# A change to a kernel

A Trainium2 kernel in raw Bass. Each change is traced through the code before it is run; then its result is given, and at the end why.

## The inputs

From the reference program:

~~~python
kernel_name = 'mk_early_fusion_embed_d1_tok_img768_r4_4d7ee8'
~~~

The reference program's inputs, by name, type and shape:

~~~text
x: float32 [16, 3, 224, 224]
x_txt: int32 [16, 512]
L0_tok_W: float32 [768, 192]
L0_tok_b: float32 [192]
L0_tok_cls: float32 [1, 192]
L0_tok_pos_embed: float32 [1, 197, 192]
L0_txt_basin_coords: float32 [32000, 64]
L0_txt_proj_w: float32 [192, 64]
L0_txt_norm_w: float32 [192]
L0_attn_w_key: float32 [512, 192]
L0_attn_w_value: float32 [512, 192]
L0_attn_w_query: float32 [512, 192]
L0_attn_w_gate: float32 [8, 192]
L0_attn_w_out: float32 [192, 512]
L0_ffn_router_w: float32 [192, 8]
L0_ffn_w_gate: float32 [8, 192, 192]
L0_ffn_w_up: float32 [8, 192, 192]
L0_ffn_w_down: float32 [8, 192, 192]
L0_ffn_ws_gate: float32 [192, 768]
L0_ffn_ws_up: float32 [192, 768]
L0_ffn_ws_down: float32 [768, 192]
L0_ffn_sg_w: float32 [192, 1]
L0_ffn_sg_b: float32 [1]
~~~

## The kernel

This version passes the check below. Parts that the changes do not touch are left out, as marked.

~~~python
import concourse.bass as bass
from concourse import mybir
from contextlib import ExitStack
F32 = mybir.dt.float32
F32R = mybir.dt.float32r
BF16 = mybir.dt.bfloat16
I32 = mybir.dt.int32
U32 = mybir.dt.uint32
ACT = mybir.ActivationFunctionType
ALU = mybir.AluOpType
AX = mybir.AxisListType
P = 128
B, T, D = 16, 709, 192
# ... lines 14 to 17 left out
STEP = 16
NCH = -(-T // STEP)
TPAD = NCH * STEP
# ... lines 21 to 27 left out
DECAY, WRITE = 0.95, 0.1
# ... lines 29 to 31 left out
        last = nc.tensor.matmul(out, lhsT, rhs, start=start and n == 0, stop=stop and n == len(pairs) - 1)
    return last
def pipeline(eng, n, ring, stages, peel=1, turn=None):
    for s in range(ring * peel):
        for lag, body in stages:
            if s >= lag:
                body(s - lag, (s - lag) % ring, (s - lag) // ring)
    with eng.Fori(peel, n // ring) as i:
        if turn:
            turn(i)
        for u in range(ring):
            for lag, body in stages:
                body(ring * i + u - lag, (u - lag) % ring, i + (u - lag) // ring)
    for s in range(n, n + max(lag for lag, _ in stages)):
        for lag, body in stages:
            if s - lag < n:
                body(s - lag, (s - lag) % ring, (s - lag) // ring)
# ... lines 49 to 52 left out
def prepare(nc, I, scratch, W, C):
# ... lines 54 to 56 left out
    with ctx:
# ... lines 58 to 61 left out
        def sem(name):
            sems.append(nc.alloc_semaphore(name))
            return sems[-1]
# ... lines 65 to 164 left out
        def _(sp):
# ... lines 166 to 190 left out
            pipeline(sp, B, 2, [(0, images)])
# ... lines 192 to 197 left out
        def _(pool):
# ... lines 199 to 232 left out
            pipeline(pool, B, 2, [(3, rms_inverse), (0, gather)], peel=2)
        @block.scalar
        def _(act):
# ... lines 236 to 249 left out
            def lead(n):
                hi, cols = pieces[n][1][0], pieces[n][2]
                act.wait_ge(s_raw[n % 2], raw_count[n + 1][n % 2])
                nc.scalar.activation(hi[:, cols], raw[n % 2][:, 0:cols.stop - cols.start], ACT.Copy).then_inc(s_hi, 1)
# ... lines 254 to 256 left out
            def leads(c, b, r):
                if isinstance(c, int) and 2 * c < len(pieces) - 1:
                    lead(2 * c)
                    lead(2 * c + 1)
            def basin_columns(c, b, r):
                act.wait_ge(s_bT, done2(c))
                act.wait_ge(s_emb, free2(c))
                nc.scalar.activation(basinT[b][:, :, :], ps_tT[b][:, 0:2 * P].rearrange("p (j n) -> p j n", j=2), ACT.Copy).then_inc(s_bTc, 1)
# ... lines 265 to 279 left out
            pipeline(act, B, 2, [(4, store_text), (1, basin_columns), (1, store_patches), (2, squares), (0, leads)], peel=2)
            lead(len(pieces) - 1)
        @block.vector
        def _(dve):
# ... lines 284 to 320 left out
            def rests(c, b, r):
                if isinstance(c, int) and 2 * c < len(pieces) - 1:
# ... lines 323 to 341 left out
            pipeline(dve, B, 2, [(3, stage_text), (0, stage_patches), (0, rests), (2, mean_square)], peel=2)
            rest(len(pieces) - 1)
        @block.tensor
        def _(pe):
# ... lines 346 to 382 left out
            pipeline(pe, B, 2, [(1, basin_transposes), (0, patches), (2, embed)])
    nc.clear_and_free_semaphores(sems)
    nc.all_engine_barrier()
def attention_tables(nc, I, scratch, C):
# ... lines 387 to 394 left out
    with ctx:
# ... lines 396 to 399 left out
        def sem(name):
            sems.append(nc.alloc_semaphore(name))
            return sems[-1]
# ... lines 403 to 449 left out
        def _(sp):
# ... lines 451 to 467 left out
            sp.dma_start(dst[DA:D, c0:NCH, :], kqT_b[DB:P, 0:TPAD - c0 * STEP, :].rearrange("d (c s) h -> d c (s h)", s=STEP)).then_inc(s_tab, 16)
# ... lines 469 to 475 left out
        def _(act):
            act.wait_ge(s_wTp, 1)
            for n, wT in enumerate((wkT[0], wkT[1], wvT[0], wvT[1])):
                r = DA if n % 2 == 0 else DB
                nc.scalar.activation(wT[:, :, :], ps[n][0:r, :].rearrange("p (m n) -> p m n", m=4), ACT.Copy).then_inc(s_wT, 1)
            for n in range(2):
                nc.scalar.activation(woT[:, 2 * n:2 * n + 2, :], ps[4 + n][:, 0:2 * D].rearrange("p (m n) -> p m n", m=2), ACT.Copy).then_inc(s_wT, 1)
            nc.scalar.activation(wgT[0][:, :], ps[6][0:DA, 0:NH], ACT.Copy).then_inc(s_wT, 1)
            nc.scalar.activation(wgT[1][:, :], ps[6][0:DB, NH:2 * NH], ACT.Copy).then_inc(s_wT, 1)
# ... lines 485 to 488 left out
            for m in range(4):
                for t in range(2):
                    for n, (a, b) in enumerate(SPLIT):
# ... lines 492 to 494 left out
                        nc.scalar.activation(kvT[:, t, a:b], ps[2 * t + n][:, 0:b - a], ACT.Copy).then_inc(s_kvc, 1)
                for h in (2 * m, 2 * m + 1):
                    for j in range(0, PER, 2):
                        bank = ps[4 + (PER * h + j) % 4]
                        act.wait_ge(s_bank, PER * h + j + 1)
                        if j < 4:
                            a, b = SPLIT[j // 2]
                            nc.scalar.activation(kqT_a[:, a:b, h], bank[:, 0:b - a], ACT.Copy).then_inc(s_evA, 1)
                        else:
# ... lines 504 to 506 left out
                            nc.scalar.activation(rows[0:n, k, 0:D], bank[0:n, 0:D], ACT.Copy)
                            nc.scalar.activation(rows[0:n, k, D:2 * D], bank[0:n, D:2 * D], ACT.Copy, scale=gscale[0:n, k, h:h + 1]).then_inc(s_evA, 1)
# ... lines 509 to 566 left out
                for k, n in enumerate(BLK):
                    bank, c = ps[2 * half + k // 4], k % 4 * P
                    last = nc.tensor.transpose(bank[0:b - a, c:c + n], h0[0:n, k, a:b], ident[0:n, 0:n])
            last.then_inc(s_x0Tp, 1)
            pe.wait_ge(s_x0T, 1)
            for k, n in enumerate(BLK):
                last = mm(nc, ps[4][0:n, k * NH:(k + 1) * NH], [(x0T[q][:, k * P:k * P + n], wgT[q][:, :]) for q in range(2)])
            last.then_inc(s_gl, 1)
            pe.wait_ge(s_gt, 2)
            for m in range(4):
                for t, wT in enumerate((wkT, wvT)):
                    for n, (a, b) in enumerate(SPLIT):
                        if m:
                            pe.wait_ge(s_kvc, 4 * m - 3 + 2 * t + n)
                        mm(nc, ps[2 * t + n][:, 0:b - a], [(wT[q][:, m, :], x0T[q][:, a:b]) for q in range(2)]).then_inc(s_kv, 1)
                pe.wait_ge(s_kvc, 4 * m + 4)
                for h in (2 * m, 2 * m + 1):
                    r = slice(h % 2 * DK, (h % 2 + 1) * DK)
                    for j in range(PER):
                        n = PER * h + j
                        bank = ps[4 + n % 4]
                        if n >= 4:
                            pe.wait_ge(s_evA if j % 2 == 0 else s_evD, (n - 4) // 2 + 1)
                        if j < 4:
                            a, b = SPLIT[j // 2]
                            if j % 2 == 0:
                                out, wcols = bank[:, 0:b - a], slice(0, DA)
                            else:
                                out, wcols = bank[DB * (j // 2):DB * (j // 2) + DB, 0:b - a], slice(DA, D)
                            last = nc.tensor.matmul(out, wq[r, m, wcols], kvT[r, 0, a:b], start=True, stop=True)
                        else:
                            k, s = j - 4, BLK[j - 4]
                            nc.tensor.matmul(bank[0:s, 0:D], kvT[r, 0, k * P:k * P + s], wq[r, m, :], start=True, stop=True)
                            last = nc.tensor.matmul(bank[0:s, D:2 * D], kvT[r, 1, k * P:k * P + s], woT[r, m, :], start=True, stop=True)
                        last.then_inc(s_bank, 1)
    nc.clear_and_free_semaphores(sems)
    nc.all_engine_barrier()
RING = 3
def done(c):
    return c + 1 + RING
def free(c):
    return c + 1
def tokens(nc, I, scratch, C, W):
    ctx = ExitStack()
    sems = []
    with ctx:
        def sb(name, shape, dt=F32):
            return ctx.enter_context(nc.sbuf_tensor(name, shape, dt))
        def ring(name, shape, dt=F32):
            return [sb(f"{name}_{n}", shape, dt) for n in range(RING)]
        def pb(name, shape, dt=F32):
            return ctx.enter_context(nc.psum_tensor(name, shape, dt))
        def sem(name):
            sems.append(nc.alloc_semaphore(name))
            return sems[-1]
        h = ring("h", [P, 2, D])
        x1 = ring("x1", [P, 2, D])
# ... lines 624 to 629 stand in the diff
        rs1 = ring("rs1", [P, 2])
        st2 = ring("st2", [P, 2, 6])
        mv2 = ring("mv2", [P, 2, 2])
        ve2 = ring("ve2", [P, 2])
        rs2 = ring("rs2", [P, 2])
        x1a = ring("x1a", [DA, 2 * P])
        x1b = ring("x1b", [DB, 2 * P])
        x2a = ring("x2a", [DA, 2 * P])
        x2b = ring("x2b", [DB, 2 * P])
        kqa = ring("kqa", [DA, P])
        kqb = ring("kqb", [DB, P])
        kqvo = ring("kqvo", [P, 2 * D])
        sc = ring("sc", [P, 2 * P])
        Ma = ring("Ma", [DA, D])
        Mb = ring("Mb", [DB, D])
        Msa = ring("Msa", [DA, D])
        Msb = ring("Msb", [DB, D])
        lg = ring("lg", [P, 2, NE + 1])
        mx = ring("mx", [P, 2, 8])
        ix = ring("ix", [P, 2, 8], U32)
        ixf = ring("ixf", [P, 2, 2])
        oh = ring("oh", [P, 4, NE])
        ohs = ring("ohs", [P, 2, NE], BF16)
        ld = ring("ld", [P, NE], BF16)
        pb8 = ring("pb8", [P, 2, NE])
        prod = ring("prod", [P, 4, NE])
        slf = ring("slf", [P, 4])
        slu = ring("slu", [P, 4], U32)
        ps_x1, ps_sc, ps_o, ps_m, ps_x2, ps_lg, ps_pos = [pb(n, [P, 512]) for n in
                                                          ("ps_x1", "ps_sc", "ps_o", "ps_m", "ps_x2", "ps_lg", "ps_pos")]
        s_h_in = [sem(f"h_in{n}") for n in range(RING)]
        s_k_in = [sem(f"k_in{n}") for n in range(RING)]
        s_h2_out = [sem(f"h2_out{n}") for n in range(RING)]
        s_x2T_out = [sem(f"x2T_out{n}") for n in range(RING)]
        s_scat = [sem(f"scattered{n}") for n in range(RING)]
        s_init = sem("init")
        s_apart_dve, s_apart_pool = sem("apart_dve"), sem("apart_pool")
        s_st1, s_ag1, s_ve1, s_rs1 = sem("stats1"), sem("aggr1"), sem("var1"), sem("rstd1")
        s_x1, s_hx = sem("x1"), sem("hx")
        s_x1Tp, s_x1T = sem("x1T_product"), sem("x1T")
        s_scp, s_sc = sem("score_product"), sem("scores")
        s_om, s_mp = sem("attention_product"), sem("write_product")
# ... lines 672 to 678 stand in the diff
        s_oh, s_ohs = sem("onehot"), sem("onehot_sum")
        s_ld = sem("load_done")
        s_posp, s_pb8, s_prod, s_slf, s_slot = sem("pos_product"), sem("pos_base"), sem("pos_chosen"), sem("slot_float"), sem("slot")
        block = ctx.enter_context(nc.Block())
        ident = C["ident"]
        c16 = DECAY ** STEP
        hb = scratch["hbuf"]
        def at(dram, c):
            return dram[bass.ds(c, 1)].rearrange("c a b -> (c a) b")
        @block.sync
        def _(sp):
            def loads(c, b, r):
                sp.wait_ge(s_hx, free(c))
                src = hb[bass.ds(c * STEP, STEP), :, :].rearrange("t (k a) d -> (t k) (a d)", a=2)
                sp.dma_start(h[b][:, :, :].rearrange("p a d -> p (a d)"), src).then_inc(s_h_in[b], 16)
            def tables(c, b, r):
                sp.wait_ge(s_om, free(c))
                sp.dma_start(kqa[b][:, :], at(scratch["kqT"], c)[0:DA, :]).then_inc(s_k_in[b], 16)
                sp.dma_start(kqb[b][:, :], at(scratch["kqT"], c)[DA:D, :]).then_inc(s_k_in[b], 16)
                src = scratch["kqvo"][bass.ds(c * STEP, STEP), :, :].rearrange("s h d -> (s h) d")
                sp.dma_start(kqvo[b][:, :], src).then_inc(s_k_in[b], 16)
            def stores(c, b, r):
                sp.wait_ge(s_h2, done(c))
                sp.dma_start(at(scratch["h2"], c), h2[b][:, :, :].rearrange("p a d -> p (a d)")).then_inc(s_h2_out[b], 16)
                sp.wait_ge(s_x2T, done(c))
                sp.dma_start(at(scratch["x2T"], c)[0:DA, :], x2a[b][:, :]).then_inc(s_x2T_out[b], 16)
                sp.dma_start(at(scratch["x2T"], c)[DA:D, :], x2b[b][:, :]).then_inc(s_x2T_out[b], 16)
            for b in range(RING):
                sp.sem_inc(s_h2_out[b], 16)
                sp.sem_inc(s_x2T_out[b], 32)
            pipeline(sp, NCH, RING, [(0, loads), (6, stores), (1, tables)], peel=2)
            for b in range(RING):
                sp.wait_ge(s_h2_out[b], 16 * (NCH // RING) + 16)
                sp.wait_ge(s_x2T_out[b], 32 * (NCH // RING) + 32)
        @block.gpsimd
        def _(pool):
            for s in (s_rs1, s_rs2):
                pool.sem_inc(s, RING)
            pool.wait_ge(s_init, 1)
            def norm1(c, b, r):
                pool.wait_ge(s_ve1, done(c))
                nc.gpsimd.tensor_tensor(rs1[b][:, :], ve1[b][:, :], C["neghalf"][:, 0:2], ALU.pow).then_inc(s_rs1, 1)
            def norm2(c, b, r):
                pool.wait_ge(s_ve2, done(c))
# ... lines 723 to 738 stand in the diff
                act.wait_ge(s_M, done(c - 1))
                nc.scalar.activation(Msa[b][:, :], Ma[b][:, :], ACT.Copy, scale=c16)
                nc.scalar.activation(Msb[b][:, :], Mb[b][:, :], ACT.Copy, scale=c16).then_inc(s_Ms, 1)
            def x2_columns(c, b, r):
                act.wait_ge(s_x2Tp, done(c))
# ... lines 744 to 755 stand in the diff
            nc.vector.memset(Mb[0][:, :], 0.0)
            nc.vector.memset(ld[0][:, :], 0.0).then_inc(s_init, 1)
            dve.wait_ge(s_init, 1)
            for s in (s_st1, s_ag1, s_ve1, s_x1, s_hx, s_sc, s_M, s_h2, s_st2, s_ag2, s_ve2, s_x2, s_lg, s_mx, s_ix,
                      s_ixf, s_oh, s_ohs, s_ld, s_pb8, s_prod, s_slf, s_slot):
                dve.sem_inc(s, RING)
            def stats1(c, b, r):
                dve.wait_ge(s_h_in[b], 16 * r + 16)
                nc.vector.bn_stats(st1[b][:, 0, :], h[b][:, 0, :])
                nc.vector.bn_stats(st1[b][:, 1, :], h[b][:, 1, :]).then_inc(s_st1, 1)
                dve.wait_ge(s_st1, done(c))
                dve.sem_inc(s_apart_dve, 1)
                nc.vector.bn_aggr(mv1[b][:, 0, :], st1[b][:, 0, :])
                nc.vector.bn_aggr(mv1[b][:, 1, :], st1[b][:, 1, :]).then_inc(s_ag1, 1)
                dve.wait_ge(s_ag1, done(c))
                nc.vector.tensor_scalar(ve1[b][:, :], mv1[b][:, :, 1], LN_EPS, None, ALU.add).then_inc(s_ve1, 1)
            def normed1(c, b, r):
                dve.wait_ge(s_rs1, done(c))
                for half in range(2):
                    last = nc.vector.tensor_scalar(x1[b][:, half, :], h[b][:, half, :], mv1[b][:, half, 0:1],
                                                   rs1[b][:, half:half + 1], ALU.subtract, ALU.mult)
                last.then_inc(s_x1, 1)
                dve.wait_ge(s_x1, done(c))
                nc.vector.tensor_tensor(hx[b][:, :, :], h[b][:, :, :], x1[b][:, :, :], ALU.add).then_inc(s_hx, 1)
            def masked(c, b, r):
                dve.wait_ge(s_scp, done(c))
                nc.vector.tensor_tensor(sc[b][:, :], ps_sc[:, 0:2 * P], C["maskf"][:, :, :, :].rearrange("p a s b -> p (a s b)"),
                                        ALU.mult).then_inc(s_sc, 1)
            def state(c, b, r):
                dve.wait_ge(s_mp, done(c))
                dve.wait_ge(s_Ms, done(c))
                dve.wait_ge(s_om, done(c - 2))
                n = (b + 1) % RING
                nc.vector.scalar_tensor_tensor(out=Ma[n][:, :], in0=ps_m[:, 0:D], scalar=c16, in1=Msa[b][:, :],
                                               op0=ALU.mult, op1=ALU.add)
                nc.vector.scalar_tensor_tensor(out=Mb[n][:, :], in0=ps_m[0:DB, D:2 * D], scalar=c16, in1=Msb[b][:, :],
                                               op0=ALU.mult, op1=ALU.add).then_inc(s_M, 1)
            def residual(c, b, r):
                dve.wait_ge(s_om, done(c))
                dve.wait_ge(s_h2_out[b], 16 * r + 16)
                nc.vector.scalar_tensor_tensor(out=h2[b][:, :, :], in0=ps_o[:, 0:2 * D].rearrange("p (a d) -> p a d", a=2),
                                               scalar=C["decay"][:, 0:1], in1=hx[b][:, :, :],
                                               op0=ALU.mult, op1=ALU.add).then_inc(s_h2, 1)
                dve.wait_ge(s_h2, done(c))
                nc.vector.bn_stats(st2[b][:, 0, :], h2[b][:, 0, :])
                nc.vector.bn_stats(st2[b][:, 1, :], h2[b][:, 1, :]).then_inc(s_st2, 1)
                dve.wait_ge(s_st2, done(c))
                dve.sem_inc(s_apart_dve, 1)
                nc.vector.bn_aggr(mv2[b][:, 0, :], st2[b][:, 0, :])
                nc.vector.bn_aggr(mv2[b][:, 1, :], st2[b][:, 1, :]).then_inc(s_ag2, 1)
                dve.wait_ge(s_ag2, done(c))
                nc.vector.tensor_scalar(ve2[b][:, :], mv2[b][:, :, 1], LN_EPS, None, ALU.add).then_inc(s_ve2, 1)
            def choose(c, b, r):
                dve.wait_ge(s_lgp, done(c))
                nc.vector.tensor_copy(lg[b][:, :, :], ps_lg[:, 0:2 * (NE + 1)].rearrange("p (a e) -> p a e", a=2)).then_inc(s_lg, 1)
                dve.wait_ge(s_lg, done(c))
                dve.sem_inc(s_apart_dve, 1)
                nc.vector.max(mx[b][:, 0, :], lg[b][:, 0, 0:NE])
                nc.vector.max(mx[b][:, 1, :], lg[b][:, 1, 0:NE]).then_inc(s_mx, 1)
                dve.wait_ge(s_mx, done(c))
                dve.sem_inc(s_apart_dve, 1)
                nc.vector.max_index(ix[b][:, 0, :], mx[b][:, 0, :], lg[b][:, 0, 0:NE])
                nc.vector.max_index(ix[b][:, 1, :], mx[b][:, 1, :], lg[b][:, 1, 0:NE]).then_inc(s_ix, 1)
                nc.vector.tensor_tensor(C["pre"][:, bass.ds(2 * c, 2), 0:1], mx[b][:, :, 0:1], mx[b][:, :, 1:2], ALU.subtract)
                nc.vector.tensor_scalar(C["pre"][:, bass.ds(2 * c, 2), 1:2], lg[b][:, :, NE:NE + 1], C["sgb"][:, 0:1], None, ALU.add)
                dve.wait_ge(s_ix, done(c))
                nc.vector.tensor_copy(ixf[b][:, :, :], ix[b][:, :, 0:2]).then_inc(s_ixf, 1)
                dve.wait_ge(s_ixf, done(c))
                nc.vector.tensor_tensor(oh[b][:, :, :], C["iota8"][:, :].unsqueeze(1).to_broadcast([P, 4, NE]),
                                        ixf[b][:, :, :].rearrange("p a (k o) -> p (a k) o", o=1).to_broadcast([P, 4, NE]),
                                        ALU.is_equal).then_inc(s_oh, 1)
                dve.wait_ge(s_oh, done(c))
                pair = oh[b][:, :, :].rearrange("p (a k) e -> p a k e", k=2)
# ... lines 829 to 836 stand in the diff
                last.then_inc(s_x2, 1)
            def slots(c, b, r):
                n = (b + 1) % RING
                dve.wait_ge(s_ohs, done(c))
                nc.vector.tensor_tensor(pb8[b][:, 0, :], ohs[b][:, 0, :], ohs[b][:, 1, :], ALU.add).then_inc(s_ld, 1)
                dve.wait_ge(s_ld, 2 * c + RING + 1)
                nc.vector.tensor_tensor(ld[n][:, :], ld[b][:, :], pb8[b][:, 0, :], ALU.add).then_inc(s_ld, 1)
                dve.wait_ge(s_ld, 2 * c + RING + 2)
                dve.wait_ge(s_posp, done(c))
                nc.vector.tensor_tensor(pb8[b][:, :, :], ps_pos[:, 0:2 * NE].rearrange("p (a e) -> p a e", a=2),
                                        C["ebase"][:, :].unsqueeze(1).to_broadcast([P, 2, NE]), ALU.add).then_inc(s_pb8, 1)
                dve.wait_ge(s_pb8, done(c))
                nc.vector.tensor_tensor(prod[b][:, :, :].rearrange("p (a k) e -> p a k e", k=2),
                                        oh[b][:, :, :].rearrange("p (a k) e -> p a k e", k=2),
                                        pb8[b][:, :, :].unsqueeze(2).to_broadcast([P, 2, 2, NE]), ALU.mult).then_inc(s_prod, 1)
                dve.wait_ge(s_prod, done(c))
# ... lines 853 to 861 stand in the diff
        def _(pe):
            for s in (s_x1Tp, s_scp, s_om, s_mp, s_x2Tp, s_lgp, s_posp):
                pe.sem_inc(s, RING)
            pe.wait_ge(s_init, 1)
            def columns(out, x, s):
                for half in range(2):
                    nc.tensor.transpose(out[:, half * P:(half + 1) * P], x[:, half, 0:DA], ident[:, :])
                    last = nc.tensor.transpose(out[0:DB, (2 + half) * P:(3 + half) * P], x[:, half, DA:D], ident[:, :])
                last.then_inc(s, 1)
            def x1_transposes(c, b, r):
                pe.wait_ge(s_x1, done(c))
                pe.wait_ge(s_x1T, done(c - 1))
                columns(ps_x1, x1[b], s_x1Tp)
            def scores(c, b, r):
                pe.wait_ge(s_x1T, done(c))
                pe.wait_ge(s_k_in[b], 48 * r + 48)
                pe.wait_ge(s_sc, done(c - 1))
                mm(nc, ps_sc[:, 0:2 * P], [(kqa[b][:, :], x1a[b][:, :]), (kqb[b][:, :], x1b[b][:, :])]).then_inc(s_scp, 1)
            def attend(c, b, r):
                pe.wait_ge(s_sc, done(c))
                pe.wait_ge(s_M, done(c - 1))
                pe.wait_ge(s_h2, done(c - 1))
                for half in range(2):
                    t = slice(half * P, (half + 1) * P)
                    last = mm(nc, ps_o[:, half * D:(half + 1) * D],
                       [(sc[b][:, t], kqvo[b][:, D:2 * D]), (x1a[b][:, t], Ma[b][:, :]), (x1b[b][:, t], Mb[b][:, :])])
                last.then_inc(s_om, 1)
            def writes(c, b, r):
                pe.wait_ge(s_k_in[b], 48 * r + 48)
                pe.wait_ge(s_M, done(c - 1))
                mm(nc, ps_m[:, 0:D], [(kqvo[b][:, 0:DA], kqvo[b][:, D:2 * D])])
                mm(nc, ps_m[0:DB, D:2 * D], [(kqvo[b][:, DA:D], kqvo[b][:, D:2 * D])]).then_inc(s_mp, 1)
            def x2_transposes(c, b, r):
                pe.wait_ge(s_x2, done(c))
                pe.wait_ge(s_x2T, done(c - 1))
                columns(ps_x2, x2[b], s_x2Tp)
            def logits(c, b, r):
                pe.wait_ge(s_x2T, done(c))
                pe.wait_ge(s_lg, done(c - 1))
                for half in range(2):
                    t = slice(half * P, (half + 1) * P)
                    last = mm(nc, ps_lg[:, half * (NE + 1):(half + 1) * (NE + 1)],
                              [(x2a[b][:, t], W["rw_a"][:, :]), (x2b[b][:, t], W["rw_b"][:, :])])
                last.then_inc(s_lgp, 1)
            def positions(c, b, r):
                pe.wait_ge(s_ohs, done(c))
                pe.wait_ge(s_ld, 2 * c + RING)
                pe.wait_ge(s_pb8, done(c - 1))
                mm(nc, ps_pos[:, 0:NE], [(C["tri"][:, :], ohs[b][:, 0, :]), (C["ones"][:, :], ld[b][:, :])])
                mm(nc, ps_pos[:, NE:2 * NE], [(C["tri"][:, :], ohs[b][:, 1, :]), (C["ones"][:, :], ohs[b][:, 0, :]),
                                              (C["ones"][:, :], ld[b][:, :])]).then_inc(s_posp, 1)
            pipeline(pe, NCH, RING, [(2, scores), (2, writes), (6, logits), (7, positions), (1, x1_transposes), (5, x2_transposes),
                                (3, attend)], peel=3)
    nc.clear_and_free_semaphores(sems)
    nc.all_engine_barrier()
GATE_UP, DOWN = 2, 5
FIELDS = 7
# ... lines 919 to 921 left out
def experts(nc, scratch, C, W):
    ctx = ExitStack()
    sems = []
    with ctx:
# ... lines 926 to 931 left out
        def sem(name):
            sems.append(nc.alloc_semaphore(name))
            return sems[-1]
# ... lines 935 to 969 left out
        s_xh, s_xl, s_xT, s_xc, s_gu, s_sg, s_hm = (sem(n) for n in
                                                    ("x_lead", "x_rest", "xT", "x_copied", "gate_up", "silu", "hidden"))
# ... lines 972 to 978 left out
        def _(pool):
# ... lines 980 to 989 left out
            def x_rest(t, b, r):
                pool.wait_ge(s_xh, tile_done(t))
                rest(nc.gpsimd, xs2[b % 2], xt[b]).then_inc(s_xl, 1)
            pipeline(pool, NTILE, TURN, [(0, x_rest)])
        @block.sync
        def _(sp):
# ... lines 996 to 999 left out
            def load(t, b, r):
                if not (isinstance(t, int) and t < TURN):
# ... lines 1002 to 1004 left out
            def store(t, b, r):
                sp.wait_ge(s_y, tile_done(t))
                sp.dma_start(scratch["ys"][bass.ds(t * P, P), :], y[b][:, :]).then_inc(s_y_out[b], 16)
            pipeline(sp, NTILE, TURN, [(7, store), (0, load)], peel=2)
# ... lines 1009 to 1011 left out
        def _(act):
            for s in (s_xh, s_sg, s_hh, s_hc, s_y):
                act.sem_inc(s, TURN)
            def x_lead(t, b, r):
                act.wait_ge(s_x_in[b], 16 * r + 16)
                act.wait_ge(s_xT, tile_done(t - 2))
                nc.scalar.activation(xs2[b % 2][:, 0:D], xt[b][:, :], ACT.Copy).then_inc(s_xh, 1)
# ... lines 1019 to 1022 left out
            def h_lead(t, b, r):
                act.wait_ge(s_hm, tile_done(t))
                act.wait_ge(s_hT, tile_done(t - 2))
                nc.scalar.activation(hs2[b % 2][:, 0:HE], hm[b % 2][:, :], ACT.Copy).then_inc(s_hh, 1)
            def h_copy(t, b, r):
                act.wait_ge(s_hT, tile_done(t))
                act.wait_ge(s_yp, tile_done(t - 2))
                nc.scalar.activation(hc[b % 2][:, :, :].rearrange("p a n -> p (a n)"), ps_hT[b % 2][:, 0:3 * P], ACT.Copy).then_inc(s_hc, 1)
            def y_copy(t, b, r):
                act.wait_ge(s_yp, tile_done(t))
                act.wait_ge(s_y_out[b], 16 * r + 16)
                nc.scalar.activation(y[b][:, :], ps_y[b % 2][:, 0:D], ACT.Copy).then_inc(s_y, 1)
            pipeline(act, NTILE, TURN, [(3, h_lead), (0, x_lead), (2, silu), (5, y_copy), (4, h_copy)], peel=2)
        @block.vector
        def _(dve):
# ... lines 1038 to 1085 left out
            pipeline(dve, NTILE, TURN, [(3, h_rest), (1, x_copy), (2, hidden)])
        @block.tensor
        def _(pe):
# ... lines 1089 to 1106 left out
            def expert(t, b, lag):
                if isinstance(t, int):
# ... lines 1109 to 1125 left out
            pipeline(pe, NTILE, TURN, [(GATE_UP, gate_up), (1, x_columns), (DOWN, down), (4, h_columns)], peel=2,
# ... lines 1127 to 1129 left out
def combine(nc, scratch, C, W, out):
# ... lines 1131 to 1133 left out
    with ctx:
        def sb(name, shape, dt=F32):
            return ctx.enter_context(nc.sbuf_tensor(name, shape, dt))
        def ring(name, shape, dt=F32):
            return [sb(f"{name}_{n}", shape, dt) for n in range(RING)]
        def pb(name, shape, dt=F32):
            return ctx.enter_context(nc.psum_tensor(name, shape, dt))
        def sem(name):
            sems.append(nc.alloc_semaphore(name))
            return sems[-1]
        th = sb("th", [P, 2 * NCH, 2])
        beta = sb("beta", [P, 2 * NCH])
        gg = sb("gg", [P, 2 * NCH, 2])
        xa = ring("xa", [P, 2 * P])
        xb = ring("xb", [P, 2 * P])
        h2 = ring("h2c", [P, 2, D])
        xah = ring("xah", [P, 2 * P], F32R)
        xal = ring("xal", [P, 2 * P], F32R)
        xbh = ring("xbh", [P, 2 * P], F32R)
        sg = [sb(f"sgs_{n}", [P, 4 * P]) for n in range(MP)]
        pm = [sb(f"pm_{n}", [P, 4 * P]) for n in range(MP)]
        ph = ring("ph", [P, MP, 4 * P], F32R)
        pl = ring("pl", [P, MP, 4 * P], F32R)
        over = sb("over", [P, NE, NCH * 4])
        gidx = sb("gidx", [P, NCH, 4], U32)
        slu = ring("sluc", [P, 4], U32)
        yy = ring("yy", [P, 4, D])
        oo = ring("oo", [P, 2, D])
        ps_g = [pb(f"ps_g{n}", [P, 512]) for n in range(MP)]
        ps_u = [pb(f"ps_u{n}", [P, 512]) for n in range(MP)]
        ps_d = pb("ps_d", [P, 512])
        s_th, s_gs, s_gates = sem("gate_tanhs"), sem("gate_step"), sem("gates_done")
        s_x_in = [sem(f"xc_in{n}") for n in range(RING)]
        s_h2_in = [sem(f"h2c_in{n}") for n in range(RING)]
        s_y_in = [sem(f"yc_in{n}") for n in range(RING)]
        s_o_out = [sem(f"o_out{n}") for n in range(RING)]
        s_over, s_gidx = sem("jumps_chosen"), sem("gather_rows")
        s_slu, s_apart = sem("slots_copied"), sem("apart_c")
        s_xh, s_xl = sem("xc_lead"), sem("xc_rest")
        s_g, s_sg, s_pm, s_ph, s_pl = (sem(n) for n in ("shared_gate_up", "shared_silu", "shared_hidden", "hidden_lead", "hidden_rest"))
        s_d, s_o1, s_o2, s_o = sem("shared_down"), sem("sum1"), sem("sum2"), sem("sum3")
        block = ctx.enter_context(nc.Block())
        def at(dram, c):
            return dram[bass.ds(c, 1)].rearrange("c a b -> (c a) b")
        def done3(c, m):
            return MP * c + m + 1 + MP
        @block.sync
        def _(sp):
            def loads(c, b, r):
                sp.wait_ge(s_xl, free(c))
                sp.dma_start(xa[b][:, :], at(scratch["x2T"], c)[0:DA, :]).then_inc(s_x_in[b], 16)
                for q in (0, DB):
                    sp.dma_start(xb[b][q:q + DB, :], at(scratch["x2T"], c)[DA:D, :]).then_inc(s_x_in[b], 16)
                sp.wait_ge(s_o1, free(c))
                sp.dma_start(h2[b][:, :, :].rearrange("p a d -> p (a d)"), at(scratch["h2"], c)).then_inc(s_h2_in[b], 16)
            def store(c, b, r):
                sp.wait_ge(s_o, done(c))
                steps = T - c * STEP if isinstance(c, int) and c == NCH - 1 else STEP
                for half in range(2):
                    dst = out.rearrange("(k a) t d -> a t k d", a=2)[half, bass.ds(c * STEP, steps), :, :]
# ... lines 1194 to 1200 stand in the diff
        def _(pool):
            pool.sem_inc(s_slu, RING)
            pool.wait_ge(s_gidx, 1)
            def gather(c, b, r):
                pool.wait_ge(s_o, free(c))
                nc.gpsimd.tensor_copy(slu[b][:, :], gidx[:, bass.ds(c, 1), :].rearrange("p c k -> p (c k)")).then_inc(s_slu, 1)
                pool.wait_ge(s_slu, done(c))
                pool.sem_inc(s_apart, 1)
                for j in range(4):
                    nc.gpsimd.indirect_dma_start(yy[b][:, j, :], None, scratch["ys"],
                                                 bass.IndirectOffsetOnAxis(ap=slu[b][:, j:j + 1], axis=0)).then_inc(s_y_in[b], 16)
            pipeline(pool, NCH, RING, [(0, gather)])
        @block.scalar
        def _(act):
            nc.scalar.activation(th[:, :, :], C["pre"][:, :, :], ACT.Tanh, scale=0.5).then_inc(s_th, 1)
            act.sem_inc(s_xh, RING)
            for s in (s_sg, s_ph):
                act.sem_inc(s, MP)
            def x_lead(c, b, r):
                act.wait_ge(s_x_in[b], 48 * r + 48)
                act.wait_ge(s_g, done3(c - RING, MP - 1) if not isinstance(c, int) or c >= RING else 1)
                nc.scalar.activation(xah[b][:, :], xa[b][:, :], ACT.Copy)
                nc.scalar.activation(xbh[b][:, :], xb[b][:, :], ACT.Copy).then_inc(s_xh, 1)
            def silus(c, b, r):
                for m in range(MP):
                    act.wait_ge(s_g, done3(c, m))
                    act.wait_ge(s_pm, done3(c - 1, m))
                    nc.scalar.activation(sg[m][:, :], ps_g[m][:, :], ACT.Silu).then_inc(s_sg, 1)
                    act.wait_ge(s_pm, done3(c, m))
                    if m == 0:
                        act.wait_ge(s_d, free(c))
                    nc.scalar.activation(ph[b][:, m, :], pm[m][:, :], ACT.Copy).then_inc(s_ph, 1)
            pipeline(act, NCH, RING, [(0, x_lead), (1, silus)])
        @block.vector
        def _(dve):
            flat = C["slots"][:, :, :].rearrange("p c k -> p (c k)")
            for e in range(1, NE):
                last = nc.vector.tensor_scalar(over[:, e, :], flat, float(e * CAP), C["jump"][:, e - 1:e], ALU.is_ge, ALU.mult)
            last.then_inc(s_over, 1)
            dve.wait_ge(s_over, 1)
            nc.vector.reduce_sum(over[:, 0, :], over[:, 1:NE, :].rearrange("p e n -> p n e"), AX.X).then_inc(s_over, 1)
            dve.wait_ge(s_over, 2)
            nc.vector.tensor_tensor(gidx[:, :, :].rearrange("p c k -> p (c k)"), flat, over[:, 0, :], ALU.subtract).then_inc(s_gidx, 1)
            dve.wait_ge(s_th, 1)
            nc.vector.tensor_scalar(C["gates"][:, :, 2:3], th[:, :, 1:2], 0.5, 0.5, ALU.mult, ALU.add)
            nc.vector.tensor_scalar(beta[:, :].unsqueeze(2), th[:, :, 1:2], -0.5, 0.5, ALU.mult, ALU.add)
            nc.vector.tensor_scalar(gg[:, :, 0:1], th[:, :, 0:1], 0.5, 0.5, ALU.mult, ALU.add)
            nc.vector.tensor_scalar(gg[:, :, 1:2], th[:, :, 0:1], -0.5, 0.5, ALU.mult, ALU.add).then_inc(s_gs, 1)
            dve.wait_ge(s_gs, 1)
            nc.vector.tensor_tensor(C["gates"][:, :, 0:2], gg[:, :, :], beta[:, :].unsqueeze(2).to_broadcast([P, 2 * NCH, 2]),
                                    ALU.mult).then_inc(s_gates, 1)
            dve.wait_ge(s_gates, 1)
            for s in (s_xl, s_o1, s_o2, s_o):
                dve.sem_inc(s, RING)
            for s in (s_pm, s_pl):
                dve.sem_inc(s, MP)
            def x_rest(c, b, r):
                dve.wait_ge(s_xh, done(c))
                nc.vector.tensor_tensor(xal[b][:, :], xa[b][:, :], xah[b][:, :].bitcast(F32), ALU.subtract)
                nc.vector.tensor_tensor(xbh[b][DB:P, :], xb[b][DB:P, :], xbh[b][DB:P, :].bitcast(F32), ALU.subtract).then_inc(s_xl, 1)
            def hiddens(c, b, r):
                for m in range(MP):
                    dve.wait_ge(s_sg, done3(c, m))
                    dve.wait_ge(s_pl, done3(c - 1, m))
                    nc.vector.tensor_tensor(pm[m][:, :], sg[m][:, :], ps_u[m][:, :], ALU.mult).then_inc(s_pm, 1)
                    dve.wait_ge(s_ph, done3(c, m))
                    nc.vector.tensor_tensor(pl[b][:, m, :], pm[m][:, :], ph[b][:, m, :].bitcast(F32), ALU.subtract).then_inc(s_pl, 1)
            def sums(c, b, r):
                dve.wait_ge(s_h2_in[b], 16 * r + 16)
                dve.wait_ge(s_d, done(c))
                dve.wait_ge(s_o_out[b], 32 * r + 32)
                for half in range(2):
                    last = nc.vector.scalar_tensor_tensor(
                        out=oo[b][:, half, :], in0=ps_d[:, half * D:(half + 1) * D],
                        scalar=C["gates"][:, bass.ds(2 * c + half, 1), 2:3].rearrange("p a k -> p (a k)"), in1=h2[b][:, half, :],
                        op0=ALU.mult, op1=ALU.add)
                last.then_inc(s_o1, 1)
                dve.wait_ge(s_y_in[b], 64 * r + 64)
                for k, s_in, s_out in ((0, s_o1, s_o2), (1, s_o2, s_o)):
                    dve.wait_ge(s_in, done(c))
                    for half in range(2):
                        last = nc.vector.scalar_tensor_tensor(
                            out=oo[b][:, half, :], in0=yy[b][:, 2 * half + k, :],
# ... lines 1284 to 1290 stand in the diff
            pe.sem_inc(s_d, RING)
            def gate_up(c, b, r):
                pe.wait_ge(s_xl, done(c))
                (wah, wal), (wbh, wbl) = W["sgu_a"], W["sgu_b"]
                for m in range(MP):
                    pe.wait_ge(s_pm, done3(c - 1, m))
                    for bank, w0 in ((ps_g[m], 0), (ps_u[m], HS)):
                        for k in range(2):
                            f = slice(w0 + (2 * m + k) * P, w0 + (2 * m + k + 1) * P)
                            last = mm(nc, bank[:, k * 2 * P:(k + 1) * 2 * P],
                                      [(wah[:, f], xah[b][:, :]), (wah[:, f], xal[b][:, :]), (wal[:, f], xah[b][:, :]),
                                       (wbh[:, f], xbh[b][:, :]), (wbl[:, f], xbh[b][:, :])])
                    last.then_inc(s_g, 1)
            def down(c, b, r):
                pe.wait_ge(s_pl, done3(c, MP - 1))
                pe.wait_ge(s_o1, done(c - 1))
                wh, wl = W["sdn"]
                for half in range(2):
                    pairs = []
                    for m in range(2 * MP):
                        t = slice(m % 2 * 2 * P + half * P, m % 2 * 2 * P + (half + 1) * P)
                        hi, lo, w = ph[b][:, m // 2, t], pl[b][:, m // 2, t], slice(m * D, (m + 1) * D)
                        pairs += [(hi, wh[:, w]), (lo, wh[:, w]), (hi, wl[:, w])]
                    last = mm(nc, ps_d[:, half * D:(half + 1) * D], pairs)
                last.then_inc(s_d, 1)
            pipeline(pe, NCH, RING, [(1, gate_up), (2, down)])
    nc.clear_and_free_semaphores(sems)
    nc.all_engine_barrier()
def launch_program(nc, I, out):
    scratch = {
        "hbuf": nc.dram_tensor("hbuf", (TPAD, B, D), F32, kind="Internal").ap(),
        "kqT": nc.dram_tensor("kqT", (NCH, D, P), F32, kind="Internal").ap(),
        "kqvo": nc.dram_tensor("kqvo", (TPAD, NH, 2 * D), F32, kind="Internal").ap(),
        "x2T": nc.dram_tensor("x2T", (NCH, D, 2 * P), F32, kind="Internal").ap(),
        "h2": nc.dram_tensor("h2", (NCH, P, 2 * D), F32, kind="Internal").ap(),
        "xs": nc.dram_tensor("xs", (ROWS, D), F32, kind="Internal").ap(),
        "ys": nc.dram_tensor("ys", (NTILE * P, D), F32, kind="Internal").ap(),
    }
    ctx = ExitStack()
    with ctx:
        def sb(name, shape, dt=F32):
            return ctx.enter_context(nc.sbuf_tensor(name, shape, dt))
        W = {name: (sb(name + "_hi", [P, n], F32R), sb(name + "_lo", [P, n], F32R))
             for name, n in (("gu_a", NE * 2 * HE), ("gu_b", NE * 2 * HE), ("dn_a", NE * D), ("dn_b", NE * D),
                             ("sgu_a", 2 * HS), ("sgu_b", 2 * HS), ("sdn", HS // P * D))}
        W["rw_a"] = sb("rw_a", [DA, NE + 1])
        W["rw_b"] = sb("rw_b", [DB, NE + 1])
        C = {"ident": sb("ident", [P, P]), "tri": sb("tri", [P, P], BF16), "ones": sb("ones", [P, P], BF16),
             "neghalf": sb("neghalf", [P, 8]), "iota8": sb("iota8", [P, NE]), "ebase": sb("ebase", [P, NE]),
             "partf": sb("partf", [P, 1]), "maskf": sb("maskf", [P, 2, STEP, HB]), "decay": sb("decay", [P, 2]),
             "sgb": sb("sgb", [P, 1]),
             "slots": sb("slots", [P, NCH, 4]), "jump": sb("jump", [P, NE]), "pre": sb("pre", [P, 2 * NCH, 2]), "gates": sb("gates", [P, 2 * NCH, 3]),
             "load": sb("load", [P, NE], BF16)}
        prepare(nc, I, scratch, W, C)
        attention_tables(nc, I, scratch, C)
        tokens(nc, I, scratch, C, W)
        experts(nc, scratch, C, W)
# ... lines 1348 to 1367 left out
~~~

## The check

Each version is built for the chip and then run in the instruction-level simulator with its race detector on. The run must end, and the outputs must be finite and agree with the reference within bounds. A version can fail by a data race, a semaphore race, a deadlock, NaN or inf, wrong values, a read of memory that it has not written, or a refusal by the build. The simulator fills memory that was never written with NaN and refuses most reads of bytes that still belong to an earlier tile.

## Change 1, to the kernel above

~~~diff
--- before.py
+++ after.py
@@ -624,6 +624,7 @@
         hx = ring("hx", [P, 2, D])
         h2 = ring("h2s", [P, 2, D])
         x2 = ring("x2", [P, 2, D])
+        x2r = ring("x2r", [P, 2, D])
         st1 = ring("st1", [P, 2, 6])
         mv1 = ring("mv1", [P, 2, 2])
         ve1 = ring("ve1", [P, 2])
@@ -672,7 +673,7 @@
         s_Ms, s_M = sem("M_scaled"), sem("M")
         s_h2 = sem("h2_done")
         s_st2, s_ag2, s_ve2, s_rs2 = sem("stats2"), sem("aggr2"), sem("var2"), sem("rstd2")
-        s_x2 = sem("x2_done")
+        s_x2, s_x2r = sem("x2_done"), sem("x2_rows")
         s_x2Tp, s_x2T = sem("x2T_product"), sem("x2T_copied")
         s_lgp, s_lg = sem("logit_product"), sem("logits")
         s_mx, s_ix, s_ixf = sem("top8"), sem("top8_index"), sem("index_float")
@@ -723,16 +724,17 @@
                 nc.gpsimd.tensor_tensor(rs2[b][:, :], ve2[b][:, :], C["neghalf"][:, 0:2], ALU.pow).then_inc(s_rs2, 1)
             def scatter(c, b, r):
                 pool.wait_ge(s_slot, done(c))
+                pool.wait_ge(s_x2r, done(c))
                 pool.sem_inc(s_apart_pool, 1)
                 for j in range(4):
                     nc.gpsimd.indirect_dma_start(scratch["xs"], bass.IndirectOffsetOnAxis(ap=slu[b][:, j:j + 1], axis=0),
-                                                 x2[b][:, j // 2, :], None).then_inc(s_scat[b], 16)
+                                                 x2r[b][:, j // 2, :], None).then_inc(s_scat[b], 16)
             pipeline(pool, NCH, RING, [(4, norm2), (0, norm1), (7, scatter)], peel=3)
             for b in range(RING):
                 pool.wait_ge(s_scat[b], 64 * (NCH // RING))
         @block.scalar
         def _(act):
-            for s in (s_x1T, s_x2T, s_Ms):
+            for s in (s_x1T, s_x2T, s_x2r, s_Ms):
                 act.sem_inc(s, RING)
             act.wait_ge(s_init, 1)
             def decay_state(c, b, r):
@@ -744,12 +746,17 @@
                 act.wait_ge(s_x2T_out[b], 32 * r + 32)
                 nc.scalar.activation(x2a[b][:, :], ps_x2[:, 0:2 * P], ACT.Copy)
                 nc.scalar.activation(x2b[b][:, :], ps_x2[0:DB, 2 * P:4 * P], ACT.Copy).then_inc(s_x2T, 1)
+            def x2_rows(c, b, r):
+                act.wait_ge(s_x2, done(c))
+                if not (isinstance(r, int) and r == 0):
+                    act.wait_ge(s_scat[b], 64 * r)
+                nc.scalar.activation(x2r[b][:, :, :], x2[b][:, :, :], ACT.Copy).then_inc(s_x2r, 1)
             def x1_columns(c, b, r):
                 act.wait_ge(s_x1Tp, done(c))
                 act.wait_ge(s_om, free(c))
                 nc.scalar.activation(x1a[b][:, :], ps_x1[:, 0:2 * P], ACT.Copy)
                 nc.scalar.activation(x1b[b][:, :], ps_x1[0:DB, 2 * P:4 * P], ACT.Copy).then_inc(s_x1T, 1)
-            pipeline(act, NCH, RING, [(2, decay_state), (1, x1_columns), (5, x2_columns)], peel=2)
+            pipeline(act, NCH, RING, [(2, decay_state), (6, x2_rows), (1, x1_columns), (5, x2_columns)], peel=3)
         @block.vector
         def _(dve):
             nc.vector.memset(Ma[0][:, :], 0.0)
@@ -829,8 +836,7 @@
                 nc.vector.tensor_tensor(ohs[b][:, :, :], pair[:, :, 0, :], pair[:, :, 1, :], ALU.add).then_inc(s_ohs, 1)
             def normed2(c, b, r):
                 dve.wait_ge(s_rs2, done(c))
-                if not (isinstance(r, int) and r == 0):
-                    dve.wait_ge(s_scat[b], 64 * r)
+                dve.wait_ge(s_x2r, free(c))
                 for half in range(2):
                     last = nc.vector.tensor_scalar(x2[b][:, half, :], h2[b][:, half, :], mv2[b][:, half, 0:1],
                                                    rs2[b][:, half:half + 1], ALU.subtract, ALU.mult)
@@ -853,9 +859,11 @@
                 nc.vector.reduce_sum(slf[b][:, :], prod[b][:, :, :], AX.X).then_inc(s_slf, 1)
                 dve.wait_ge(s_slf, done(c))
                 nc.vector.tensor_copy(C["slots"][:, bass.ds(c, 1), :].rearrange("p c k -> p (c k)"), slf[b][:, :])
+                if not (isinstance(r, int) and r == 0):
+                    dve.wait_ge(s_scat[b], 64 * r)
                 nc.vector.tensor_copy(slu[b][:, :], slf[b][:, :]).then_inc(s_slot, 1)
             pipeline(dve, NCH, RING, [(4, residual), (1, normed1), (5, normed2), (2, masked), (2, state), (7, slots), (6, choose), (0, stats1)],
-                     peel=3)
+                     peel=4)
             dve.wait_ge(s_ld, 2 * NCH + RING)
             nc.vector.tensor_copy(C["load"][:, :], ld[NCH % RING][:, :])
         @block.tensor
@@ -1194,7 +1202,7 @@
                     sp.dma_start(dst, oo[b][0:steps * HB, half, :]).then_inc(s_o_out[b], 16)
             for b in range(RING):
                 sp.sem_inc(s_o_out[b], 32)
-            pipeline(sp, NCH, RING, [(0, loads), (4, store)], peel=2)
+            pipeline(sp, NCH, RING, [(0, loads), (5, store)], peel=2)
             for b in range(RING):
                 sp.wait_ge(s_o_out[b], 32 * (NCH // RING) + 32)
         @block.gpsimd
@@ -1284,7 +1292,7 @@
                             scalar=C["gates"][:, bass.ds(2 * c + half, 1), k:k + 1].rearrange("p a k -> p (a k)"), in1=oo[b][:, half, :],
                             op0=ALU.mult, op1=ALU.add)
                     last.then_inc(s_out, 1)
-            pipeline(dve, NCH, RING, [(0, x_rest), (2, sums), (1, hiddens)])
+            pipeline(dve, NCH, RING, [(1, hiddens), (0, x_rest), (3, sums)])
         @block.tensor
         def _(pe):
             pe.sem_inc(s_g, MP)
~~~

### Trace

1. The diff, in order:
- tokens gains ring `x2r`, 3 × [P,2,D] fp32, and semaphore `s_x2r`.
- Pool `scatter` also waits on `s_x2r` and sends from `x2r`.
- ACT seeds `s_x2r` by RING, gains `x2_rows` (lag 6), and peel goes 2 to 3.
- DVE `normed2` loses its `s_scat` wait and gains `s_x2r, free(c)`. `slots` gains the `s_scat` wait before the `slu` write, and peel goes 3 to 4.
- combine: SP `store` lag 4 to 5. DVE `sums` lag 2 to 3, with `hiddens` now ahead of `x_rest`.

2. Constants: NCH = ceil(709/16) = 45, RING = 3, 15 turns, done(c) = c+4, free(c) = c+1.

3. Space. `x2r` adds 3 × 384 × 4 = 4608 bytes per partition, in tokens only. Printed tokens buffers: six rings of 4608 with `x2r`, 12288 for x1a..x2b, 3072 for kqa and kqb, 4608 for kqvo, 3072 for sc, 9216 for the M buffers, a few KiB of small ones: about 63 KiB. Even with MP = 2, combine holds about 24 KiB in ph/pl, 8 in sg/pm, 15 in x buffers, 9 in yy, 9 in h2/oo, 6 in over: above 70 KiB. The pools are scoped per phase and share the same persistent weights, so tokens does not appear to become the peak.

4. Is `x2r` written before it is read? `nc.scalar.activation(x2r[b]..., x2[b]..., ACT.Copy).then_inc(s_x2r, 1)` follows `act.wait_ge(s_x2, done(c))`. Seed 3: chunk 0 raises it to 4, chunk 2 to 6, chunk 44 to 48. `scatter(0)` waits for 4, `scatter(44)` for 48. The increment sits on the engine instruction, which the Trainium skill's PSUM page says fires on completion. Both operands are fp32 in SBUF on ScalarE with shape [P,2,192]: legal.

5. Can `x2r[b]` be overwritten while a scatter still reads it? For c = 3, r = 1, `act.wait_ge(s_scat[0], 64)`: chunk 0 posts 4 × 16 = 64. Could chunk 3's own DMAs fill the count? They need `s_x2r >= 7`, which comes after this wait. So the value is exactly the full total, which the skill's DMA page requires. For c = 44, r = 14, it waits for 896, the sum of 14 earlier scatters on slot 2. The gate closes both the data and the semaphore question.

6. `slu[b]` was formerly protected through the wait in `normed2(c)`. Now `slots(c)` waits `s_scat[b] >= 64*r` just before `tensor_copy(slu[b]...)`. `scatter(c)` needs `s_slot` done(c), raised afterwards, so its increments cannot meet this wait either. The earlier `C["slots"]` copy touches no DMA source.

7. Peeling. ACT peel 3: steps 0..8 emit x2_rows 0..2 with integer r = 0, skipping the wait. In the loop i = 3, u = 0: c = 3, b = 0, r = 3 + (-6)//3 = 1. Tail steps 45..50 give c = 39..44. DVE peel 4: steps 0..11 emit slots 0..4, where c = 3 and 4 have integer r = 1 and do wait for 64. Loop i = 4, u = 0: c = 5, b = 2, r = 4 + (-7)//3 = 1. normed2 at i = 4, u = 0 is c = 7, b = 1. Each chunk occurs once.

8. Who else reads `x2[b]`, now that `normed2(c)` no longer waits for the scatter? x2_rows(c-3): `s_x2r >= c+1` with seed 3 means c-2 chunks finished, that is 0..c-3. For c = 3 the value 4 is chunk 0. The other reader is PE `columns(ps_x2, x2[b], s_x2Tp)` for c-3, on which `normed2` has no direct wait. DVE step s runs normed2(s-5) and choose(s-6). Before normed2(c) at step c+5, step c+4 ran choose(c-2), which waited for `s_lgp` done(c-2). logits(c-2) waited for `s_x2T` done(c-2), whose x2_columns waited for `s_x2Tp` done(c-2). That is beyond transposes(c-3). For c = 3: choose(1) at step 7 precedes normed2(3) at step 8. Ordered.

9. Did the removed wait cover anything else? `rs2[b]`: norm2(c) needs ve2(c), after normed2(c-3) in DVE order. `ohs`, `ld`: slots waits `s_posp`. These waits remain.

10. Can tokens deadlock? x2_rows(c) stands in ACT step c+6 ahead of x1_columns(c+5). It needs normed2(c), DVE step c+5, and scatter(c-3), Pool step c+4. That Pool step needs norm2(c), norm1(c+4) and slots(c-3), all from DVE step c+4, plus x2_rows(c-3) from ACT step c+3. x1_columns(c+5) itself needs x1(c+5) from DVE step c+6, so the new waits ask for older work. DVE step c+5 asks ACT for Ms(c+3), from ACT step c+5, and x2_rows(c-3). PE attend(c+1), step c+4, needs x1T(c+1) and x1T(c+2), steps up to c+3. slots(c), DVE step c+7, needs Pool step c+4. No edge turns back.

11. First trips with seeds: normed2(0..2) wait 1, 2, 3, met by the ACT seed of 3, which ACT issues before waiting on `s_init`. All `s_x2r` increments come from ACT. Final `s_scat[b]` is 64 × 15 = 960 and Pool waits for that.

12. combine, SP and DVE. sums(c) is now in DVE step c+3 and waits `s_o_out[b] >= 32r+32`, meaning store(c-3), in SP step c+2. Reaching that requires loads(c+2), which waits `s_o1` free(c+2): sums(c-1), DVE step c+2. Met. loads(c+3) issues xa/xb before its `s_o1` wait for sums(c), so x_lead(c+3) and x_rest(c+3) can run ahead of sums(c) in the same DVE step. For c = 3: store(0) is at SP step 5, sums(3) at DVE step 6, loads(6) waits `s_o1 >= 7`, met by sums(3) after seed 3. No cycle.

13. `hiddens` now comes before `x_rest`. hiddens(s-1) needs gate_up(s-1), which needs `s_xl` done(s-1) from DVE step s-1. ACT's x_lead(s) before silus(s-1) needs loads(s), which needs x_rest(s-3) and sums(s-4). Both are from earlier DVE steps.

14. Overwrites in combine. `pl[b]` by hiddens(c), step c+1: sums(c-3), step c, waited `s_d` done(c-3), so down(c-3) has read it. `ps_d`: down(c) waits `s_o1` done(c-1). `xal`/`xbh`: x_lead waits for `s_g` of c-3. `h2[b]` reload waits for sums(c-3); `yy[b]` gather waits `s_o` free(c). `oo[b]` waits for store(c-3).

15. Bounds. sums in the loop at i = 1, u = 0: c = 0, r = 0, so `bass.ds(2*c+half,1)` starts at 0. SP store, peel 2: c = 0 at step 5, then i = 2, u = 0 gives c = 1, b = 1, r = 0. Chunk 44 falls in the tail with integer c, so `steps` = 709-704 = 5. Final `s_o_out` is 32 + 15 × 32 = 512, the waited value.

16. Forecast: the riskiest access is `normed2` writing `x2[b]` with its scatter wait gone. It is closed by `dve.wait_ge(s_x2r, free(c))` for the copy, and by choose(c-2)'s `s_lgp` wait for the transposes. `slu` has its own moved wait. No fault was found; what remains is unseen lines and total space.

Verdict before the run: it passes the check (chance of passing: 88 in 100).

### Result

The version passed the check.

## Why change 1 passed

A near version failed with a data race:

~~~text
RaceCondition: Single-core race (core 0)
WRITE(slu_2) without proper synchronization with prior op READ(slu_2) that updates scattered2 to 848, but this WRITE only waited on scattered2 >= 832 since its last clear or decrement (17 increments before that are not counted).
Prior Instruction I-2039 :  PL DMACopy out=[dt.float32@xs_set:[[192, 94208], [1, 192]]] in=[dt.float32@x2r_2_set:[[384, 128], [1, 192]], dt.uint32@slu_2_set:[[4, 128], [1, 1]], R[Pool_last_index_2037]] queue=qPoolDynamic mode=Copy oob_is_err=True cce_op=AluOpType.bypass single_packet=False ant_dge_precooked=False  update:S[scattered2]+=16
[cut]
~~~

From that version to this one:

~~~diff
--- before.py
+++ after.py
@@ -860,7 +860,9 @@
                 dve.wait_ge(s_slf, done(c))
                 nc.vector.tensor_copy(C["slots"][:, bass.ds(c, 1), :].rearrange("p c k -> p (c k)"), slf[b][:, :])
+                if not (isinstance(r, int) and r == 0):
+                    dve.wait_ge(s_scat[b], 64 * r)
                 nc.vector.tensor_copy(slu[b][:, :], slf[b][:, :]).then_inc(s_slot, 1)
             pipeline(dve, NCH, RING, [(4, residual), (1, normed1), (5, normed2), (2, masked), (2, state), (7, slots), (6, choose), (0, stats1)],
-                     peel=3)
+                     peel=4)
             dve.wait_ge(s_ld, 2 * NCH + RING)
             nc.vector.tensor_copy(C["load"][:, :], ld[NCH % RING][:, :])
~~~

`slu[b]` is the offset operand of four indirect DMAs per chunk. Before the change `normed2(c)` held `dve.wait_ge(s_scat[b], 64 * r)`, and since `slots(c)` follows it on the same engine, that wait also covered the `slu` write. Moving the DMA source to `x2r` took the wait out of `normed2`.

ACT's new wait in `x2_rows` guards `x2r`, but DVE's wait on `s_x2r` at `free(c)` names the copy of chunk c-3 and not its scatter. The line that keeps `slu` right is the new `dve.wait_ge(s_scat[b], 64 * r)` before `nc.vector.tensor_copy(slu[b][:, :], slf[b][:, :])`.

The near version lacks that wait and has `peel=3` in the DVE pipeline, where this one has `peel=4`; the peel count adds no wait. Its message names a WRITE of `slu_2` against a scatter's READ that takes `scattered2` to 848 = 13 × 64 + 16, the first DMA of slot 2's fourteenth chunk, c = 41. The writer had only 832 = 13 × 64 behind it. The next write of `slu_2` is c = 44, r = 14, where the restored wait asks for 896. That the writer is chunk 44 is likely; the message does not name it.

Rule, from the message and the DMA page: the index tile of an indirect DMA may be rewritten by another engine only after that DMA's full completion count.

On a chip. No chip run of this version is shown, and a pass in the simulator leaves that open.

The trace in hindsight. The forecast was right. Steps 5 and 6 decided it: one wait per buffer, each at exactly 64r, with the increments of `scatter(c)` gated behind both.

The counts of step 4 hold: with seed 3, chunk 0 gives 4, chunk 2 gives 6 and chunk 44 gives 3 + 45 = 48. 

Step 3 rested on left-out values (`MP`, the weights' sizes) and an incomplete comparison of phases; the pass settles that the build found space. Step 13 relies on the printed stage order only. The peel boundaries recount correctly: chunk 5 is the first looped `slots`, with r = 1.

To carry over. When a DMA's data source moves to a new buffer and its completion wait moves along, check every other operand of that DMA, the index tile included, for a later writer that the old wait also covered.
